# A change to a kernel

A Trainium2 kernel in raw Bass. Each change is traced through the code before it is run; then its result is given, and at the end why.

## The inputs

From the reference program:

~~~python
kernel_name = 'mk_gnn_resnorm_d4_gnn_r8_1d918b'
~~~

The reference program's inputs, by name, type and shape:

~~~text
x: float32 [12500, 64]
src: int32 [200000]
dst: int32 [200000]
edge_attr_32: float32 [200000, 32]
edge_type_16: int32 [200000]
L0_gnn_W1: float32 [64, 256]
L0_gnn_b1: float32 [256]
L0_gnn_W2: float32 [256, 64]
L0_gnn_b2: float32 [64]
L1_gnn_mW1: float32 [160, 128]
L1_gnn_mb1: float32 [128]
L1_gnn_mW2: float32 [128, 64]
L1_gnn_mb2: float32 [64]
L1_gnn_uW1: float32 [128, 128]
L1_gnn_ub1: float32 [128]
L1_gnn_uW2: float32 [128, 64]
L1_gnn_ub2: float32 [64]
L2_gnn_Wl1: float32 [64, 128]
L2_gnn_Wr1: float32 [64, 128]
L2_gnn_b1: float32 [128]
L2_gnn_gamma1: float32 [128]
L2_gnn_beta1: float32 [128]
L2_gnn_Wl2: float32 [128, 64]
L2_gnn_Wr2: float32 [128, 64]
L2_gnn_b2: float32 [64]
L3_gnn_weight: float32 [16, 64, 64]
~~~

## The kernel

This version passes the check below. Parts that the changes do not touch are left out, as marked.

~~~python
from contextlib import ExitStack
import concourse.bass as bass
from concourse import mybir
from concourse.alu_op_type import AluOpType as ALU
F32 = mybir.dt.float32
I32 = mybir.dt.int32
I16 = mybir.dt.int16
ACT = mybir.ActivationFunctionType
AX = mybir.AxisListType
N = 12500
E = 200000
D = 64
H = 128
DE = 32
R = 16
P = 128
GROUP = 8
SUPER = GROUP * P
SLOTS = 4
SUPERS = -(-E // (SUPER * SLOTS)) * SLOTS
TURNS = SUPERS // SLOTS
CHUNKS = SUPERS * GROUP
UNIT = 250
HALF = UNIT // 2
UNITS = N // UNIT
WIN = P - DE
NPAD = N + P + 44
LAYERS = 5
LN_EPS = 1e-5
# ... lines 30 to 36 stand in the diff
               uW1, ub1, uW2, ub2, Wl1, Wr1, sb1, gamma, beta, Wl2, Wr2, sb2, Wrel, out):
    ctx = ExitStack()
    with ctx:
        def sb(name, shape, dt=F32):
            return ctx.enter_context(nc.sbuf_tensor(name, shape, dt))
# ... lines 42 to 50 left out
        dst_rows = dram("dst_rows", [1, (SUPERS + 2) * SUPER], I16)
        X = sb("X", [P, 2 * UNITS, D + 1])
        AGG = sb("AGG", [P, NPAD])
        HT = sb("HT", [P, N])
        INV = sb("INV", [P, 2 * UNITS])
        SRC = sb("SRC", [P, CHUNKS + SLOTS * GROUP], I32)
        IDX3 = sb("IDX3", [P, CHUNKS + SLOTS * GROUP], I32)
        DREL = sb("DREL", [P, SUPERS + 1, GROUP])
        FIRST = sb("FIRST", [P, SUPERS + 2])
        FIRSTP = sb("FIRSTP", [P, SUPERS + 2])
        FIRST_I = sb("FIRST_I", [1, SUPERS + 2], I32)
        WINS_I = sb("WINS_I", [1, SUPERS + 2], I32)
        DONE_I = sb("DONE_I", [1, TURNS + 1], I32)
        IDXB = sb("IDXB", [P, SLOTS, GROUP], I32)
        G = sb("G", [P, SLOTS, GROUP, P])
        OH = sb("OH", [P, 2, GROUP, WIN])
        DCUR = sb("DCUR", [P, GROUP])
        FCUR = sb("FCUR", [P, 1])
        MIXT = HT[:, 0:2 * SUPER].rearrange("p (b e) -> p b e", b=2)
        o = 2 * SUPER
        MIXW = HT[:, o:o + 2 * H].rearrange("p (b n) -> p b n", b=2)
        o += 2 * H
        MOREW = HT[0:WIN, o:o + H]
        o += H
        HID = HT[:, o:o + 2 * SUPER].rearrange("p (b e) -> p b e", b=2)
        o += 2 * SUPER
        DROW = HT[0:WIN, o:o + SUPER].bitcast(I16).rearrange("p (b e) -> p b e", b=2)
        o += SUPER
# ... lines 79 to 85 left out
        FA = sb("FA", [1, 2, SUPERS])
        IOTA = sb("IOTA", [P, P])
        PIOTA = sb("PIOTA", [P, 1])
        IDENT = sb("IDENT", [P, P])
        ONES = sb("ONES", [P, HALF])
        ZERO = sb("ZERO", [P, UNIT])
# ... lines 92 to 113 left out
        Z = sb("Z", [P, UNIT])
        XU = sb("XU", [P, 2, D + 1])
        IU = sb("IU", [P, 2])
        XT = sb("XT", [D + 1, UNIT])
        POS = sb("POS", [P, 2 * UNIT])
        NEG = sb("NEG", [P, 2 * UNIT])
        HB = POS[:, 0:UNIT]
        Y = sb("Y", [P, 2, H])
        Y2 = sb("Y2", [P, 2, H])
        XS = sb("XS", [P, 2, D])
        ST6 = sb("ST6", [P, 2, 6])
        MV = sb("MV", [P, 2, 2])
# ... lines 126 to 128 left out
        RS = sb("RS", [P, 2])
        STG = sb("STG", [P, 2, R * D])
        GH = STG[:, 0, 0:2 * H].rearrange("p (a c) -> p a c", a=2)
        MM = STG[:, 0, 0:2 * SUPERS]
        MR = STG[:, 1, 0:2 * SUPERS]
        BST = sb("BST", [P, UNITS, 6])
        BMV = sb("BMV", [P, 2])
        BT = sb("BT", [P, 4])
# ... lines 137 to 151 stand in the diff
        x_loaded = sem("x_loaded")
        loaded = sem("loaded")
        agg_zero = sem("agg_zero")
# ... lines 155 to 164 left out
        added = sem("added")
        pool_go, act_go, dve_go = sem("pool_go"), sem("act_go"), sem("dve_go")
# ... lines 167 to 171 left out
        hotT_ready = sem("hotT_ready")
# ... lines 173 to 178 left out
        staged = [sem(f"staged{p}") for p in range(LAYERS)]
        cleared = [sem(f"cleared{p}") for p in range(LAYERS)]
# ... lines 181 to 185 left out
        x_kept = [sem(f"x_kept{p}") for p in range(LAYERS)]
# ... lines 187 to 189 left out
        l0_hidden, l0_pos, l0_neg = sem("l0_hidden"), sem("l0_pos"), sem("l0_neg")
        l0_exp, l0_elu = sem("l0_exp"), sem("l0_elu")
# ... lines 192 to 195 left out
        l2_flipped, l2_kept, l2_stats = sem("l2_flipped"), sem("l2_kept"), sem("l2_stats")
        bn_step, bn_var, bn_root, bn_ready = sem("bn_step"), sem("bn_var"), sem("bn_root"), sem("bn_ready")
# ... lines 198 to 201 left out
        early = [
# ... lines 203 to 206 left out
            (MIXW[WIN:P, 0, :], mW1[2 * D:2 * D + DE, :]), (MIXW[WIN:P, 1, :], mW1[2 * D:2 * D + DE, :]),
            (mw2T[:, :], mW2T), (mb2c[:, :], mb2), (u1[0:D, :], uW1[0:D, :]), (uw1b[:, :], uW1[D:2 * D, :]),
            (GROW[:, :], gamma.rearrange("h o -> o h").to_broadcast([P, H])),
# ... lines 210 to 214 left out
        def rows_of(tab, u):
            return tab[bass.ds(u * UNIT, UNIT), :].rearrange("(a p) c -> p a c", p=HALF)
        def within(at):
            return nc.s_assert_within(at, 0, N)
# ... lines 219 to 240 left out
        def _(sp):
            for h in range(SLOTS):
                sp.dma_start(IDXB[:, h, :], src_c[:, h * GROUP:(h + 1) * GROUP]).then_inc(idx_staged[h], 16)
            sp.dma_start(DI, dst_c).then_inc(x_in, 16)
            sp.dma_start(SRC[:, 0:CHUNKS], src_c).then_inc(src_in, 16)
            sp.dma_start(AGG[0:D, 0:N], xT).then_inc(loaded, 16)
# ... lines 247 to 250 left out
            sp.dma_start(near_tab[N:N + P, :], ZERO[:, 0:H]).then_inc(rows_out, 16)
            sp.dma_start(near_tab[N + P:NPAD, :], ZERO[0:NPAD - N - P, 0:H]).then_inc(rows_out, 16)
            sp.wait_ge(prep, ROWS_READY)
            sp.dma_start(dst_rows[0, 0:SUPERS * SUPER].rearrange("(p c) -> p c", p=P), DST16).then_inc(rows_out, 16)
            sp.dma_start(dst_rows[0, SUPERS * SUPER:].rearrange("(p c) -> p c", p=P),
                         ZERO[:, 0:GROUP].bitcast(I16)).then_inc(rows_out, 16)
            def stream(s, b):
                w0 = sp.value_load(FIRST_I[0:1, bass.ds(s, 1)], min_val=0, max_val=N)
                sp.dma_start(MIXT[WIN:P, b, :], efT[:, bass.ds(s * SUPER, SUPER)]).then_inc(ef_in[b], 16)
                sp.dma_start(DROW[:, b, :], dst_rows[:, bass.ds(s * SUPER, SUPER)].to_broadcast([WIN, SUPER]))\
                  .then_inc(ef_in[b], 16)
                sp.dma_start(MIXW[0:WIN, b, :], near_tab[bass.ds(w0, WIN), :]).then_inc(ef_in[b], 16)
                n = sp.value_load(WINS_I[0:1, bass.ds(s, 1)], min_val=1, max_val=P + 4)
                with sp.If(n > 1):
# ... lines 265 to 270 left out
                    sp.sem_inc(sp_go, 1)
# ... lines 272 to 275 left out
            for p in range(LAYERS):
                numbers = IDX3 if p == 4 else SRC
                if p == 4:
                    sp.wait_ge(prep, TABLES_READY)
                for h in range(SLOTS if p else 0):
                    sp.wait_ge(gathered[h], 16 * GROUP * TURNS * p)
                    sp.wait_ge(idx_staged[h], 16 * (TURNS + 1) * p)
                    sp.dma_start(IDXB[:, h, :], numbers[:, h * GROUP:(h + 1) * GROUP]).then_inc(idx_staged[h], 16)
                if p == 1:
                    sp.wait_ge(rows_out, ROWS_OUT)
                    sp.wait_ge(prep, TABLES_READY)
# ... lines 287 to 289 left out
                with sp.Fori(0, TURNS) as i:
                    for h in range(SLOTS):
                        sp.wait_ge(gathered[h], slot_gathered(p, i))
                        sp.sem_inc(sp_go, 1)
                        sp.dma_start(IDXB[:, h, :], numbers[:, bass.ds(i * (SLOTS * GROUP) + (SLOTS + h) * GROUP, GROUP)])\
                          .then_inc(idx_staged[h], 16)
                        if p == 1:
                            sp.wait_ge(pre_done, i * SLOTS + (h + 2))
                            sp.sem_inc(sp_go, 1)
# ... lines 299 to 303 left out
        def _(pool):
            nc.gpsimd.memset(SRC[:, CHUNKS:], 0).then_inc(const_pool, 1)
            nc.gpsimd.memset(IDX3[:, CHUNKS:], 0).then_inc(const_pool, 1)
            nc.gpsimd.iota(IOTA[:, :], [[1, P]], base=0, channel_multiplier=0,
                           allow_small_or_imprecise_dtypes=True).then_inc(const_pool, 1)
            nc.gpsimd.iota(PIOTA[:, :], [[0, 1]], base=0, channel_multiplier=1,
                           allow_small_or_imprecise_dtypes=True).then_inc(const_pool, 1)
            def gathers(p, i, h):
# ... lines 312 to 314 left out
                else:
                    pool.wait_ge(summed, i * SLOTS + (SUPERS * p + h + 1))
                pool.sem_inc(pool_go, 1)
                for j in range(GROUP):
                    pool.indirect_dma_start(
                        out=G[:, h, j, 0:tabs[p].shape[1]], out_offset=None, in_=tabs[p],
                        in_offset=bass.IndirectOffsetOnAxis(ap=IDXB[:, h, j:j + 1], axis=0),
                    ).then_inc(gathered[h], 16)
            tabs = [x, far_tab, x2_tab, h_tab, rel_tab]
            for p in range(LAYERS):
# ... lines 325 to 333 left out
                if p == 0:
                    for h in range(SLOTS):
                        gathers(0, 0, h)
                        if h == 0:
                            pool.wait_ge(prep, SPANS_READY)
                            nc.gpsimd.partition_all_reduce(MR, MM, P, RMAX).then_inc(spans_out, 1)
                    start = 1
                with pool.Fori(start, TURNS) as i:
                    for h in range(SLOTS):
# ... lines 343 to 348 stand in the diff
            def flip_copy(p, u):
                m = D + 1 if p == 1 else D
                act.wait_ge(flipped[p], u + 1)
                nc.scalar.activation(XT[0:m, :], PT[0:m, :], ACT.Copy).then_inc(flip_copied[p], 1)
            def tile_free(p, u):
# ... lines 354 to 366 stand in the diff
                    flip_copy(0, u)
                    tile_free(0, u)
                    act.wait_ge(l0_maps, u + 1)
                    nc.scalar.activation(STG[0:HALF, :, 0:2 * H], NA[0:HALF, :].rearrange("p (a c) -> p a c", a=2),
                                         ACT.Copy).then_inc(l0_maps_copied, 1)
                    act.wait_ge(l0_maps_copied, u + 1)
# ... lines 373 to 378 stand in the diff
                    act.wait_ge(l1_hidden, u + 1)
                    nc.scalar.activation(POS[:, 0:UNIT], NA[:, 0:UNIT], ACT.Relu, bias=ub1c[:, 0:1])\
                        .then_inc(l1_relu, 1)
                if stage == 3:
                    root(1, u)
# ... lines 384 to 389 stand in the diff
                    act.wait_ge(l2_products, u + 1)
                    for a in range(2):
                        last = nc.scalar.activation(Y2[0:HALF, a, :], NA[0:HALF, a * H:(a + 1) * H], ACT.Copy,
                                                    scale=IU[0:HALF, a:a + 1])
                    last.then_inc(l2_scaled, 1)
                    root(2, u)
                if stage == 3:
                    act.wait_ge(h_ready, u + 1)
                    act.dma_start(rows_of(h_tab, u), GH[0:HALF, :, :]).then_inc(stored[2], 16)
                    act.wait_ge(l2_flipped, u + 1)
                    act.sem_inc(act_go, 1)
# ... lines 401 to 406 stand in the diff
                    act.wait_ge(l3_products, u + 1)
                    for a in range(2):
                        last = nc.scalar.activation(Y2[0:HALF, a, 0:D], NB[0:HALF, a * D:(a + 1) * D], ACT.Copy,
                                                    scale=IU[0:HALF, a:a + 1])
                    last.then_inc(l3_scaled, 1)
# ... lines 412 to 415 left out
                if stage == 3:
                    flip_copy(3, u)
                    tile_free(3, u)
                    for a in range(2):
                        for k in (2 * a, 2 * a + 1):
                            c = slice(k % 2 * 512, k % 2 * 512 + 512)
                            act.wait_ge(l3_map, u * 4 + (k + 1))
                            nc.scalar.activation(STG[0:HALF, a, c], PH[a][0:HALF, c], ACT.Copy)\
                                .then_inc(l3_map_copied, 1)
                        act.wait_ge(l3_map_copied, u * 4 + (2 * a + 2))
# ... lines 426 to 431 stand in the diff
                    act.wait_ge(x_new[4], u + 1)
                    act.dma_start(rows_of(out, u), XS[0:HALF, :, :]).then_inc(stored[4], 16)
# ... lines 434 to 437 left out
            for p in range(LAYERS):
                act.sem_inc(stored[p], STORE[p])
            act.wait_ge(zero_ready, 1)
            nc.scalar.copy(AGG[D:P, 0:N].rearrange("p (u n) -> p u n", n=UNIT),
                           ZERO[D:P, :].unsqueeze(1).to_broadcast([P - D, UNITS, UNIT])).then_inc(agg_zero, 1)
            nc.scalar.copy(AGG[:, N:NPAD], ZERO[:, 0:NPAD - N]).then_inc(agg_zero, 1)
            act.wait_ge(loaded, ALL_LOADED)
# ... lines 445 to 451 stand in the diff
                    act.wait_ge(bn_ready, 1)
                    act.wait_ge(stored[2], all_stored(2))
                with act.Fori(0, TURNS) as i:
                    turn_units = units_of_turn(act, i)
                    for h in range(SLOTS):
                        if p == 1:
                            act.wait_ge(mixed, i * SLOTS + (SLOTS + h + 1))
                            nc.scalar.activation(HID[:, h % 2, :], HID[:, h % 2, :], ACT.Relu).then_inc(relu_done, 1)
# ... lines 460 to 467 stand in the diff
        @block.vector
        def _(dve):
            step = [0]
            def link(ins):
                step[0] += 1
                ins.then_inc(prep, 1)
                dve.wait_ge(prep, step[0])
# ... lines 475 to 477 left out
            nc.vector.memset(ZERO[:, :], 0.0).then_inc(zero_ready, 1)
            dve.wait_ge(x_in, 16)
            link(nc.vector.tensor_copy(DF, DI))
            DFv = DF.rearrange("p (s j) -> p s j", j=GROUP)
            link(nc.vector.tensor_reduce(MM[:, 0:SUPERS], DFv, AX.X, ALU.max))
            link(nc.vector.tensor_reduce(MR[:, 0:SUPERS], DFv, AX.X, ALU.min))
            link(nc.vector.tensor_scalar_mul(MM[:, SUPERS:], MR[:, 0:SUPERS], -1.0))
            link(nc.vector.memset(FIRST[:, SUPERS:], 0.0))
# ... lines 486 to 491 stand in the diff
            link(nc.vector.tensor_scalar(FIRSTP[:, :], FIRST[:, :], PIOTA[:, 0:1], None, ALU.add))
            link(nc.vector.tensor_copy(FIRST_I[:, :], FIRST[0:1, :]))
            link(nc.vector.tensor_tensor(DREL[:, 0:SUPERS, :], DFv,
                                         FIRST[:, 0:SUPERS].unsqueeze(2).to_broadcast([P, SUPERS, GROUP]),
                                         ALU.subtract))
            link(nc.vector.tensor_copy(DREL[:, SUPERS, :], DREL[:, 0, :]))
            assert WIN == 3 * 32 and N // 32 < 512
            link(nc.vector.tensor_tensor(FA[:, 0, 0:SUPERS], MR[0:1, 0:SUPERS], FIRST[0:1, 0:SUPERS], ALU.subtract))
            wins = WINS_I[:, 0:SUPERS]
            link(nc.vector.tensor_copy(wins, FA[:, 0, 0:SUPERS]))
            link(nc.vector.tensor_single_scalar(wins, wins, 5, ALU.logical_shift_right))
            link(nc.vector.tensor_scalar(wins, wins, 171.0, None, ALU.mult))
            link(nc.vector.tensor_single_scalar(wins, wins, 9, ALU.logical_shift_right))
            link(nc.vector.tensor_scalar(wins, wins, 1.0, None, ALU.add))
            link(nc.vector.memset(FA[:, :, :], float(N)))
            link(nc.vector.tensor_reduce(FA[:, 0, 0:TURNS], FIRST[0:1, 0:SUPERS].rearrange("p (i h) -> p i h", h=SLOTS),
                                         AX.X, ALU.min))
            a = 0
            for k in (1, 2, 4, 8, 16, 32):
                link(nc.vector.tensor_tensor(FA[:, 1 - a, 0:TURNS], FA[:, a, 0:TURNS], FA[:, a, k:k + TURNS], ALU.min))
                a = 1 - a
            link(nc.vector.tensor_scalar(FA[:, 1 - a, 0:TURNS], FA[:, a, 0:TURNS], -(UNIT - 1) / 2, 1.0 / UNIT,
                                         ALU.add, ALU.mult))
            link(nc.vector.tensor_scalar_max(FA[:, a, 0:TURNS], FA[:, 1 - a, 0:TURNS], 0.0))
            link(nc.vector.tensor_copy(DONE_I[:, 1:], FA[:, a, 0:TURNS]))
            link(nc.vector.memset(DONE_I[:, 0:2], 0))
            dve.wait_ge(rows_in, 16)
            link(nc.vector.tensor_copy(DST16, T1))
            assert step[0] == ROWS_READY, step[0]
            dve.wait_ge(products, 1)
            link(nc.vector.tensor_copy(mu[:, :], NA[:, 0:H]))
            link(nc.vector.tensor_copy(u1[D:D + 1, :], NB[0:1, 0:H]))
            dve.wait_ge(agg_zero, 2)
            dve.sem_inc(mixed, SLOTS)
# ... lines 526 to 538 stand in the diff
            far = dve.alloc_register("dve_far")
            steps = dve.alloc_register("dve_steps")
            more = dve.alloc_register("dve_more")
            for reg in (far, steps, more):
                dve.reg_mov(reg, 0)
            def far_link(ins):
                ins.then_inc(far_step, 1)
# ... lines 546 to 561 stand in the diff
                with dve.If(n > 1):
                    w0 = dve.value_load(FIRST_I[0:1, bass.ds(s, 1)], min_val=0, max_val=N)
                    dve.wait_ge(added, s + (SUPERS * p + 2))
                    far_link(nc.vector.tensor_scalar(DCUR[:, :], targets(s), 0.0, None, ALU.add))
                    with dve.Fori(1, n) as it:
                        far_link(nc.vector.tensor_scalar(DCUR[:, :], DCUR[:, :], -float(WIN), None, ALU.add))
# ... lines 568 to 582 stand in the diff
                    dve.wait_ge(pre_done, t + 2)
                    far_link(nc.vector.tensor_scalar(FCUR[:, :], FIRSTP[:, bass.ds(t, 1)], 0.0, None, ALU.add))
                    with dve.Fori(1, n) as it:
                        dve.reg_add(more, more, 1)
                        dve.wait_ge(more_done, dve.snap(more))
                        far_link(nc.vector.tensor_scalar(FCUR[:, :], FCUR[:, :], float(WIN), None, ALU.add))
                        nc.vector.tensor_scalar(MIXT[0:WIN, b, :], DROW[:, b, :], FCUR[0:WIN, 0:1], None,
                                                ALU.is_equal).then_inc(more_hot, 1)
                    dve.wait_ge(more_done, dve.snap(dve.snap(more) + 1))
                    dve.sem_inc(dve_go, 1)
            def move(dst, src_):
                return nc.vector.tensor_scalar(dst, src_, 1.0, None, ALU.mult)
            def steps_of(p, u, before=0):
                count = [before]
                def run(*instructions):
                    count[0] += 1
                    instructions[-1].then_inc(chain[p], 1)
                    dve.wait_ge(chain[p], u * CHAIN[p] + count[0])
# ... lines 601 to 616 stand in the diff
                dve.sem_inc(dve_go, 1)
                run(nc.vector.bn_aggr(MV[0:HALF, 0, :], ST6[0:HALF, 0, :]),
                    nc.vector.bn_aggr(MV[0:HALF, 1, :], ST6[0:HALF, 1, :]))
                nc.vector.tensor_scalar(VE[0:HALF, :], MV[0:HALF, :, 1], LN_EPS, None, ALU.add).then_inc(var_ready[p], 1)
# ... lines 621 to 624 left out
                for a_ in range(2):
                    last = nc.vector.tensor_scalar(XS[0:HALF, a_, :], Y[0:HALF, a_, 0:D], MV[0:HALF, a_, 0:1],
                                                   RS[0:HALF, a_:a_ + 1], ALU.subtract, ALU.mult)
                last.then_inc(x_new[p], 1)
                if p < 4:
                    dve.wait_ge(x_new[p], u + 1)
                    move(X[0:HALF, bass.ds(u * 2, 2), 0:D], XS[0:HALF, :, :]).then_inc(x_kept[p], 1)
            def inverse_norm(p, u, run, w, n, k):
                y = Y[0:HALF, :, 0:w]
                run(nc.vector.tensor_tensor(Y2[0:HALF, :, 0:w], y, y, ALU.mult))
                run(nc.vector.tensor_reduce(SS[0:HALF, :], Y2[0:HALF, :, 0:w], AX.X, ALU.add))
                nc.vector.tensor_scalar(VE[0:HALF, :], SS[0:HALF, :], NORM_FLOOR_SQ, None, ALU.max)\
                  .then_inc(var_ready[p], 1)
                dve.wait_ge(root_ready[p], u * n + (k + 1))
                run(nc.vector.reciprocal(RS[0:HALF, :], SQ[0:HALF, :]))
# ... lines 640 to 648 stand in the diff
                    for a_ in range(2):
                        last = nc.vector.tensor_scalar(NEG[:, a_ * UNIT:(a_ + 1) * UNIT],
                                                       NA[:, a_ * UNIT:(a_ + 1) * UNIT],
                                                       b1c[:, a_:a_ + 1], 0.0, ALU.add, ALU.min)
                    last.then_inc(l0_neg, 1)
                    degree = NB[0:HALF, 508:510]
                    move(X[0:HALF, bass.ds(u * 2, 2), D], degree)
                    run(nc.vector.tensor_scalar(IU[0:HALF, :], degree, 1.0, None, ALU.max))
                    run(nc.vector.reciprocal(SS[0:HALF, :], IU[0:HALF, :]))
# ... lines 658 to 664 stand in the diff
                    dve.wait_ge(y_ready[0], u + 1)
                    run(nc.vector.tensor_tensor(Y[0:HALF, :, 0:D], halves(NB[0:HALF, 0:2 * D]), XU[0:HALF, :, 0:D],
                                                ALU.add))
# ... lines 668 to 675 stand in the diff
                    run(nc.vector.tensor_tensor(Y[0:HALF, :, 0:D], halves(NB[0:HALF, 0:2 * D]), XU[0:HALF, :, 0:D],
                                                ALU.add))
# ... lines 678 to 685 stand in the diff
                    run(nc.vector.tensor_tensor(Y[0:HALF, :, :], halves(NB[0:HALF, 0:2 * H], H), Y2[0:HALF, :, :],
                                                ALU.add))
                    inverse_norm(2, u, run, H, 1, 0)
                    for a_ in range(2):
                        last = nc.vector.tensor_scalar(Y2[0:HALF, a_, :], Y[0:HALF, a_, :], RS[0:HALF, a_:a_ + 1],
                                                       None, ALU.mult)
                    last.then_inc(l2_normed, 1)
# ... lines 693 to 699 stand in the diff
                    dve.wait_ge(l2_kept, u + 1)
                    dve.sem_inc(dve_go, 1)
                    nc.vector.bn_stats(BST[:, bass.ds(u, 1), :].rearrange("p a c -> p (a c)"), NA[:, 0:UNIT])\
                      .then_inc(l2_stats, 1)
            def batch_norm():
                dve.wait_ge(l2_stats, UNITS)
                nc.vector.bn_aggr(BMV[:, :], BST[:, :, :].rearrange("p u c -> p (u c)")).then_inc(bn_step, 1)
                dve.wait_ge(bn_step, 1)
                nc.vector.tensor_scalar(BT[:, 0:1], BMV[:, 1:2], BN_EPS, None, ALU.add).then_inc(bn_var, 1)
                dve.wait_ge(bn_root, 1)
                nc.vector.reciprocal(BT[:, 2:3], BT[:, 1:2]).then_inc(bn_step, 1)
                dve.wait_ge(bn_step, 2)
                nc.vector.tensor_tensor(BSC[:, :], BT[:, 2:3], gam[:, :], ALU.mult).then_inc(bn_step, 1)
                dve.wait_ge(bn_step, 3)
                nc.vector.tensor_tensor(BT[:, 3:4], BMV[:, 0:1], BSC[:, :], ALU.mult).then_inc(bn_step, 1)
                nc.vector.tensor_tensor(BC[:, 0:1], BMV[:, 0:1], gam[:, :], ALU.mult).then_inc(bn_step, 1)
                nc.vector.tensor_tensor(BC[:, 1:2], BT[:, 1:2], bet[:, :], ALU.mult).then_inc(bn_step, 1)
                dve.wait_ge(bn_step, 6)
                nc.vector.tensor_tensor(BC[:, 2:3], BC[:, 1:2], BC[:, 0:1], ALU.subtract).then_inc(bn_step, 1)
# ... lines 719 to 738 stand in the diff
                    run(nc.vector.tensor_tensor(Y[0:HALF, :, 0:D], halves(NA[0:HALF, 0:2 * D]), Y2[0:HALF, :, 0:D],
                                                ALU.add))
                    add_normed(run, 0)
                    dve.sem_inc(dve_go, 1)
                if stage == 2:
                    run, done = steps_of(3, u, 5)
                    add_normed(run, 1)
# ... lines 746 to 753 stand in the diff
                    run(nc.vector.tensor_tensor(Y[0:HALF, :, 0:D], halves(NB[0:HALF, 0:2 * D]), XU[0:HALF, :, 0:D],
                                                ALU.add))
                    layer_norm(4, u, run)
                    done()
            node = [node0, node1, node2, node3, node4]
            for p in range(LAYERS):
# ... lines 760 to 767 stand in the diff
                    more_hot_T(0, 0)
                with dve.Fori(0, TURNS) as i:
                    turn_units = units_of_turn(dve, i)
                    for h in range(SLOTS):
                        if p == 1:
# ... lines 773 to 775 left out
                            nc.vector.tensor_tensor(HID[:, h % 2, :], PH[h % 2][:, :],
                                                    G[:, h, :, :].rearrange("p j c -> p (j c)"), ALU.add)\
                              .then_inc(mixed, 1)
# ... lines 779 to 798 stand in the diff
                    batch_norm()
        @block.tensor
        def _(pe):
            def mm(dst, lhsT, rhs, start=True, stop=True):
                return nc.tensor.matmul(dst, lhsT, rhs, start=start, stop=stop, skip_group_check=True)
            def with_bias(dst, lhsT, rhs, bias):
                mm(dst, lhsT, rhs, stop=False)
                return mm(dst, ONES[0:1, 0:HALF], bias, start=False)
            def half(a):
                return slice(a * HALF, (a + 1) * HALF)
            pe.sem_inc(more_done, 1)
            pe.sem_inc(pre_done, 1)
            pe.wait_ge(loaded, ALL_LOADED)
            mm(NA[:, 0:H], mw2T[:, :], uw1b[:, :])
            mm(NB[0:1, 0:H], mb2c[:, :], uw1b[:, :]).then_inc(products, 1)
            pe.wait_ge(prep, PREP_READY)
            pe.sem_inc(pe_go, 1)
            far = pe.alloc_register("pe_far")
            more = pe.alloc_register("pe_more")
            for reg in (far, more):
                pe.reg_mov(reg, 0)
# ... lines 820 to 830 stand in the diff
                    pe.wait_ge(bn_relu, i * SLOTS + (h + 1))
                else:
                    pe.wait_ge(gathered[h], i * (16 * GROUP) + 16 * GROUP * (TURNS * p + 1))
                with pe.If(n > 1):
                    with pe.Fori(1, n) as it:
# ... lines 836 to 840 left out
                    pe.sem_inc(pe_go, 1)
                sum_window(p, h, m).then_inc(summed, 1)
            def pre(t, b, uses, first=False):
                n = pe.value_load(WINS_I[0:1, bass.ds(t, 1)], min_val=1, max_val=P + 4)
                pe.wait_ge(ef_in[b], uses * 48)
                pe.wait_ge(hotT_ready, t + 1)
                if not first:
                    pe.wait_ge(mixed, t + (SLOTS - 1))
                pe.sem_inc(pe_go, 1)
                for j in range(GROUP):
                    c = slice(j * P, (j + 1) * P)
                    last = mm(PH[b][:, c], MIXT[:, b, c], MIXW[:, b, :], j % 4 == 0, j % 4 == 3)
                last.then_inc(pre_done, 1)
                with pe.If(n > 1):
                    with pe.Fori(1, n) as it:
# ... lines 856 to 860 left out
                        for j in range(GROUP):
                            c = slice(j * P, (j + 1) * P)
                            last = mm(PH[b][:, c], MIXT[0:WIN, b, c], MOREW, False, j % 4 == 3)
                        last.then_inc(more_done, 1)
            def flip(p, tile, m):
                for a in range(2):
                    last = mm(PT[0:m, half(a)], tile[0:HALF, a, 0:m], IDENT[0:HALF, 0:HALF])
                last.then_inc(flipped[p], 1)
            def node0(u, stage):
                if stage == 1:
                    pe.wait_ge(staged[0], u + 1)
                    for a in range(2):
                        mm(NA[:, a * UNIT:(a + 1) * UNIT], w1[:, a * H:(a + 1) * H], Z[0:D, :])
                        last = mm(NB[0:HALF, 508 + a:509 + a], Z[D:D + 1, half(a)], ONES[D:D + 1, 0:1])
                    last.then_inc(l0_hidden, 1)
                if stage == 2:
                    pe.wait_ge(l0_elu, u + 1)
                    for a in range(2):
                        dst = NB[0:HALF, a * D:(a + 1) * D]
                        mm(dst, NEG[:, half(a)], w2[:, 0, :], stop=False)
                        mm(dst, NEG[:, UNIT + a * HALF:UNIT + (a + 1) * HALF], w2[:, 1, :], False, False)
                        last = mm(dst, ONES[0:1, 0:HALF], b2r, False)
                    last.then_inc(y_ready[0], 1)
                if stage == 3:
# ... lines 885 to 887 left out
                    for a in range(2):
                        last = with_bias(NA[0:HALF, a * 2 * H:(a + 1) * 2 * H], XT[0:D, half(a)], wfn[:, :], mb1r)
                    last.then_inc(l0_maps, 1)
                    pe.wait_ge(l0_maps_copied, u + 1)
                    pe.sem_inc(pe_go, 1)
            def node1(u, stage):
                if stage == 1:
                    pe.wait_ge(staged[1], u + 1)
                    flip(1, XU, D + 1)
                if stage == 2:
                    pe.wait_ge(flip_copied[1], u + 1)
                    mm(NA[:, 0:UNIT], u1[:, :], XT[:, :], stop=False)
                    mm(NA[:, 0:UNIT], mu[:, :], Z[:, :], False).then_inc(l1_hidden, 1)
                if stage == 3:
                    pe.wait_ge(l1_relu, u + 1)
                    for a in range(2):
                        last = with_bias(NB[0:HALF, a * D:(a + 1) * D], POS[:, half(a)], uw2[:, :], ub2r)
                    last.then_inc(y_ready[1], 1)
            def node2(u, stage):
                if stage == 1:
                    pe.wait_ge(staged[2], u + 1)
                    flip(2, XU, D)
                if stage == 2:
                    pe.wait_ge(flip_copied[2], u + 1)
                    for a in range(2):
                        mm(NA[0:HALF, a * H:(a + 1) * H], Z[0:D, half(a)], wl1[:, :])
                        last = with_bias(NB[0:HALF, a * H:(a + 1) * H], XT[0:D, half(a)], wr1[:, :], sb1r)
                    last.then_inc(l2_products, 1)
                if stage == 3:
                    pe.wait_ge(l2_normed, u + 1)
                    for a in range(2):
                        last = mm(NA[:, half(a)], Y2[0:HALF, a, :], IDENT[0:HALF, 0:HALF])
                    last.then_inc(l2_flipped, 1)
            def batch_norm_row():
                pe.wait_ge(bn_ready, 1)
                mm(NA[:, 0:H], BC[:, 2:3].to_broadcast([P, P]), IDENT[:, :]).then_inc(bn_rows, 1)
            def node3(u, stage):
                if stage == 1:
                    pe.wait_ge(staged[3], u + 1)
                    pe.wait_ge(l3_hot, u + 1)
                    for a in range(2):
                        mm(NB[0:HALF, a * D:(a + 1) * D], Z[:, half(a)], wl2[:, :])
                        last = with_bias(NA[0:HALF, a * D:(a + 1) * D], HB[:, half(a)], wr2[:, :], sb2r)
                    last.then_inc(l3_products, 1)
                if stage == 3:
# ... lines 933 to 935 left out
                    for k in range(4):
                        c = slice(k % 2 * 512, k % 2 * 512 + 512)
                        mm(PH[k // 2][0:HALF, c], XT[0:D, half(k // 2)], wrel[:, c]).then_inc(l3_map, 1)
            def node4(u, stage):
                if stage == 1:
                    pe.wait_ge(staged[4], u + 1)
                    for a in range(2):
                        last = mm(NB[0:HALF, a * D:(a + 1) * D], Z[0:D, half(a)], IDENT[0:D, 0:D])
                    last.then_inc(y_ready[4], 1)
            node = [node0, node1, node2, node3, node4]
            for p in range(LAYERS):
# ... lines 947 to 949 left out
                with pe.Fori(0, TURNS) as i:
                    turn_units = units_of_turn(pe, i)
                    for h in range(SLOTS):
                        n = pe.value_load(WINS_I[0:1, bass.ds(i * SLOTS + h, 1)], min_val=1, max_val=P + 4)
# ... lines 954 to 958 left out
                units(pe, left, UNITS, node[p])
                if p == 2:
                    batch_norm_row()
def kernel(x, src, dst, edge_attr_32, edge_type_16, L0_gnn_W1, L0_gnn_b1, L0_gnn_W2, L0_gnn_b2,
# ... lines 963 to 968 left out
    def padded(a, last, fill):
        a = np.asarray(a)
        out = np.full(a.shape[:-1] + (last,), fill, a.dtype)
# ... lines 972 to 998 left out
~~~

## The check

Each version is built for the chip and then run in the instruction-level simulator with its race detector on. The run must end, and the outputs must be finite and agree with the reference within bounds. A version can fail by a data race, a semaphore race, a deadlock, NaN or inf, wrong values, a read of memory that it has not written, or a refusal by the build. The simulator fills memory that was never written with NaN and refuses most reads of bytes that still belong to an earlier tile.

## Change 1, to the kernel above

~~~diff
--- before.py
+++ after.py
@@ -30,7 +30,7 @@
 BN_EPS = 1e-5
 NORM_FLOOR_SQ = 1e-24
 RMAX = bass.bass_isa.ReduceOp.max
-SPANS_READY, ROWS_READY, PREP_READY, TABLES_READY = 5, 31, 33, 35
+SPANS_READY, ROWS_READY, PREP_READY, TABLES_READY = 5, 33, 35, 38
 ROWS_OUT = 4 * 16
 CHAIN = [6, 4, 4, 12, 4]
 def gnn_kernel(nc, x, xT, src_c, dst_c, dst_r, type_c, efT, W1, b1, W2, b2, mW1, mb1, mW2T, mb2,
@@ -137,15 +137,19 @@
         BSC = sb("BSC", [P, 1])
         BSH = sb("BSH", [P, 1])
         BC = sb("BC", [P, 3])
-        CROW = sb("CROW", [P, H])
         GROW = sb("GROW", [P, H])
         def pb(name, shape):
             return ctx.enter_context(nc.psum_tensor(name, shape, F32))
         PH = [pb("PH0", [P, SUPER]), pb("PH1", [P, SUPER])]
-        PAG = [pb("PAG0", [P, 512]), pb("PAG1", [P, 512])]
+        PAG = pb("PAG", [P, 512])
+        CONST = pb("CONST", [P, 512])
         NA = pb("NA", [P, 512])
         NB = pb("NB", [P, 512])
         PT = NB[:, 256:256 + UNIT]
+        IOTA_P = CONST[:, 0:WIN]
+        PIOTA_P = CONST[:, WIN:WIN + 1]
+        CROW_P = CONST[:, P:P + H]
+        GROW_P = CONST[:, 2 * P:2 * P + H]
         x_in = sem("x_in")
         src_in = sem("src_in")
         rows_in = sem("rows_in")
@@ -343,6 +347,18 @@
                         gathers(p, i, h)
         @block.scalar
         def _(act):
+            def copy(dst, src_):
+                return nc.scalar.activation(dst, src_, ACT.Copy)
+            def fetch(p, u, m):
+                copy(Z[0:m, :], AGG[0:m, bass.ds(u * UNIT, UNIT)])
+                if p in (2, 3):
+                    copy(IU[0:HALF, :], INV[0:HALF, bass.ds(u * 2, 2)])
+                last = copy(XU[0:HALF, :, :] if p else XU[0:HALF, :, 0:D],
+                            X[0:HALF, bass.ds(u * 2, 2), :] if p else X[0:HALF, bass.ds(u * 2, 2), 0:D])
+                last.then_inc(staged[p], 1)
+                act.wait_ge(staged[p], u + 1)
+                act.sem_inc(act_go, 1)
+                copy(AGG[:, bass.ds(u * UNIT, UNIT)], ZERO[:, :]).then_inc(cleared[p], 1)
             def root(p, u, n=1, k=0):
                 act.wait_ge(var_ready[p], u * n + (k + 1))
                 nc.scalar.activation(SQ[0:HALF, :], VE[0:HALF, :], ACT.Sqrt).then_inc(root_ready[p], 1)
@@ -354,13 +370,16 @@
                 act.wait_ge(stored[p], u * STORE[p] + STORE[p])
                 act.sem_inc(act_go, 1)
             def node0(u, stage):
+                if stage == 0:
+                    fetch(0, u, D + 1)
                 if stage == 1:
                     act.wait_ge(l0_neg, u + 1)
                     for a in range(2):
                         last = nc.scalar.activation(POS[:, a * UNIT:(a + 1) * UNIT], NA[:, a * UNIT:(a + 1) * UNIT],
                                                     ACT.Relu, bias=b1c[:, a:a + 1])
                     last.then_inc(l0_pos, 1)
-                    nc.scalar.activation(NEG[:, :], NEG[:, :], ACT.Exp).then_inc(l0_exp, 1)
+                    act.wait_ge(l0_pos, u + 1)
+                    nc.scalar.activation(NA[:, 0:2 * UNIT], NEG[:, :], ACT.Exp).then_inc(l0_exp, 1)
                 if stage == 2:
                     root(0, u)
                 if stage == 3:
@@ -373,6 +392,8 @@
                     act.dma_start(rows_of(far_tab, u), STG[0:HALF, :, 0:H]).then_inc(stored[0], 16)
                     act.dma_start(rows_of(near_tab, u), STG[0:HALF, :, H:2 * H]).then_inc(stored[0], 16)
             def node1(u, stage):
+                if stage == 0:
+                    fetch(1, u, H)
                 if stage == 1:
                     flip_copy(1, u)
                 if stage == 2:
@@ -384,6 +405,8 @@
                     act.wait_ge(x_new[1], u + 1)
                     act.dma_start(rows_of(x2_tab, u), XS[0:HALF, :, :]).then_inc(stored[1], 16)
             def node2(u, stage):
+                if stage == 0:
+                    fetch(2, u, D)
                 if stage == 1:
                     flip_copy(2, u)
                 if stage == 2:
@@ -401,6 +424,7 @@
                     nc.scalar.activation(HT[:, bass.ds(u * UNIT, UNIT)], NA[:, 0:UNIT], ACT.Copy).then_inc(l2_kept, 1)
             def node3(u, stage):
                 if stage == 0:
+                    fetch(3, u, H)
                     nc.scalar.activation(HB, HT[:, bass.ds(u * UNIT, UNIT)], ACT.Relu,
                                          bias=BSH[:, 0:1], scale=BSC[:, 0:1]).then_inc(l3_hot, 1)
                 if stage == 1:
@@ -426,6 +450,8 @@
                         act.dma_start(rel_tab[bass.ds(u * (UNIT * R) + a * (HALF * R), HALF * R), :]
                                       .rearrange("(p r) d -> p (r d)", r=R), STG[0:HALF, a, :]).then_inc(stored[3], 16)
             def node4(u, stage):
+                if stage == 0:
+                    fetch(4, u, D)
                 if stage == 2:
                     root(4, u)
                 if stage == 3:
@@ -445,7 +471,10 @@
             act.dma_start(X[0:HALF, :, 0:D], x.rearrange("(a p) c -> p a c", p=HALF)).then_inc(x_loaded, 16)
             act.wait_ge(prep, TABLES_READY)
             act.sem_inc(act_go, 1)
+            act.wait_ge(x_loaded, 16)
             for p in range(LAYERS):
+                if p and p != 3:
+                    act.wait_ge(x_kept[p - 1], UNITS)
                 if p == 2:
                     act.wait_ge(ef_in[1], 48 * (SUPERS // 2 + 1))
                 if p == 3:
@@ -460,8 +489,12 @@
                         if p == 3:
                             act.wait_ge(bn_shifted, i * SLOTS + (h + 1))
                             nc.scalar.activation(G[:, h, :, :], G[:, h, :, :], ACT.Relu).then_inc(bn_relu, 1)
+                        if h == 0:
+                            act.wait_ge(added, i * SLOTS + (SUPERS * p + 2))
+                            act.sem_inc(act_go, 1)
                         stage_of_turn(act, turn_units, node[p], h)
                 left = first_left(act)
+                act.wait_ge(added, SUPERS * (p + 1) + 2)
                 units(act, left, UNITS, node[p])
                 if p == 2:
                     batch_norm_root()
@@ -486,6 +519,8 @@
             assert step[0] == SPANS_READY
             dve.wait_ge(const_pool, 4)
             link(nc.vector.tensor_scalar(IDENT[:, :], IOTA[:, :], PIOTA[:, 0:1], None, ALU.is_equal))
+            link(nc.vector.tensor_copy(IOTA_P, IOTA[:, 0:WIN]))
+            link(nc.vector.tensor_copy(PIOTA_P, PIOTA[:, :]))
             dve.wait_ge(spans_out, 1)
             link(nc.vector.memset(WINS_I[:, SUPERS:], 1))
             link(nc.vector.tensor_scalar_mul(FIRST[:, 0:SUPERS], MR[:, SUPERS:], -1.0))
@@ -526,13 +561,14 @@
             dve.sem_inc(added, 2)
             assert step[0] == PREP_READY, step[0]
             def one_hot(b, d):
-                return nc.vector.tensor_tensor(OH[:, b, :, :], IOTA[:, 0:WIN].unsqueeze(1).to_broadcast([P, GROUP, WIN]),
+                return nc.vector.tensor_tensor(OH[:, b, :, :], IOTA_P.unsqueeze(1).to_broadcast([P, GROUP, WIN]),
                                                d.unsqueeze(2).to_broadcast([P, GROUP, WIN]), ALU.is_equal)
             def targets(s):
                 return DREL[:, bass.ds(s, 1), :].rearrange("p a j -> p (a j)")
             one_hot(0, targets(0)).then_inc(onehot_ready, 1)
             dve.wait_ge(src_in, 16)
             dve.wait_ge(loaded, ALL_LOADED)
+            link(nc.vector.tensor_copy(GROW_P, GROW[:, :]))
             link(nc.vector.tensor_scalar(DI, SRC[:, 0:CHUNKS], float(R), None, ALU.mult))
             link(nc.vector.tensor_tensor(IDX3[:, 0:CHUNKS], IDX3[:, 0:CHUNKS], DI, ALU.add))
             assert step[0] == TABLES_READY, step[0]
@@ -546,16 +582,15 @@
                 dve.reg_add(steps, steps, 1)
                 dve.wait_ge(far_step, dve.snap(steps))
                 dve.sem_inc(dve_go, 1)
-            def add_window(b, m, at):
+            def add_window(m, at):
                 dst = AGG[0:m, bass.ds(at, WIN)]
-                return nc.vector.tensor_tensor(dst, dst, PAG[b][0:m, 0:WIN], ALU.add)
-            def add_super(p, s, h, m):
-                b = h % 2
+                return nc.vector.tensor_tensor(dst, dst, PAG[0:m, 0:WIN], ALU.add)
+            def add_super(p, s, m):
                 w0 = dve.value_load(FIRST_I[0:1, bass.ds(s, 1)], min_val=0, max_val=N)
                 n = dve.value_load(WINS_I[0:1, bass.ds(s, 1)], min_val=1, max_val=P + 4)
                 dve.wait_ge(summed, s + (SUPERS * p + SLOTS + 1))
                 dve.wait_ge(added, s + (SUPERS * p + 2))
-                add_window(b, m, w0).then_inc(added, 1)
+                add_window(m, w0).then_inc(added, 1)
             def far_super(p, s, h, m):
                 b = h % 2
                 n = dve.value_load(WINS_I[0:1, bass.ds(s, 1)], min_val=1, max_val=P + 4)
@@ -568,15 +603,16 @@
                         one_hot(b, DCUR[:, :]).then_inc(far_hot, 1)
                         dve.reg_add(far, far, 1)
                         dve.wait_ge(far_summed, dve.snap(far))
-                        far_link(add_window(b, m, within(w0 + it * WIN)))
+                        far_link(add_window(m, within(w0 + it * WIN)))
                     one_hot(b, targets(s)).then_inc(far_hot, 1)
             def hot_T(t, b, uses, first=False):
                 dve.wait_ge(ef_in[b], uses * 48)
                 if not first:
                     dve.wait_ge(pre_done, t)
                 dve.sem_inc(dve_go, 1)
-                nc.vector.tensor_scalar(MIXT[0:WIN, b, :], DROW[:, b, :], FIRSTP[0:WIN, bass.ds(t, 1)], None,
-                                        ALU.is_equal).then_inc(hotT_ready, 1)
+                nc.vector.scalar_tensor_tensor(MIXT[0:WIN, b, :], DROW[:, b, :], FIRST[0:WIN, bass.ds(t, 1)],
+                                               PIOTA_P[0:WIN, :].to_broadcast([WIN, SUPER]),
+                                               ALU.subtract, ALU.is_equal).then_inc(hotT_ready, 1)
             def more_hot_T(t, b):
                 n = dve.value_load(WINS_I[0:1, bass.ds(t, 1)], min_val=1, max_val=P + 4)
                 with dve.If(n > 1):
@@ -601,16 +637,6 @@
                 def done():
                     assert count[0] == CHAIN[p], (p, count[0])
                 return run, done
-            def fetch(p, u, m):
-                move(Z[0:m, :], AGG[0:m, bass.ds(u * UNIT, UNIT)])
-                if p in (2, 3):
-                    move(IU[0:HALF, :], INV[0:HALF, bass.ds(u * 2, 2)])
-                last = move(XU[0:HALF, :, :] if p else XU[0:HALF, :, 0:D],
-                            X[0:HALF, bass.ds(u * 2, 2), :] if p else X[0:HALF, bass.ds(u * 2, 2), 0:D])
-                last.then_inc(staged[p], 1)
-                dve.wait_ge(staged[p], u + 1)
-                nc.vector.tensor_scalar(AGG[:, bass.ds(u * UNIT, UNIT)], ZERO[:, :], 0.0, None, ALU.add)\
-                  .then_inc(cleared[p], 1)
             def layer_norm(p, u, run, n=1, k=0):
                 run(nc.vector.bn_stats(ST6[0:HALF, 0, :], Y[0:HALF, 0, 0:D]),
                     nc.vector.bn_stats(ST6[0:HALF, 1, :], Y[0:HALF, 1, 0:D]))
@@ -640,9 +666,6 @@
             def halves(t, w=D):
                 return t.rearrange("p (a c) -> p a c", c=w)
             def node0(u, stage):
-                if stage == 0:
-                    dve.wait_ge(x_loaded, 16)
-                    fetch(0, u, D + 1)
                 if stage == 1:
                     run, done = steps_of(0, u)
                     dve.wait_ge(l0_hidden, u + 1)
@@ -658,7 +681,7 @@
                     move(INV[0:HALF, bass.ds(u * 2, 2)], SS[0:HALF, :])
                     dve.wait_ge(l0_pos, u + 1)
                     dve.wait_ge(l0_exp, u + 1)
-                    nc.vector.scalar_tensor_tensor(NEG[:, :], NEG[:, :], -1.0, POS[:, :], ALU.add, ALU.add)\
+                    nc.vector.scalar_tensor_tensor(NEG[:, :], NA[:, 0:2 * UNIT], -1.0, POS[:, :], ALU.add, ALU.add)\
                       .then_inc(l0_elu, 1)
                 if stage == 2:
                     run, done = steps_of(0, u, 2)
@@ -668,8 +691,6 @@
                     layer_norm(0, u, run)
                     done()
             def node1(u, stage):
-                if stage == 0:
-                    fetch(1, u, H)
                 if stage == 3:
                     run, done = steps_of(1, u)
                     dve.wait_ge(y_ready[1], u + 1)
@@ -678,8 +699,6 @@
                     layer_norm(1, u, run)
                     done()
             def node2(u, stage):
-                if stage == 0:
-                    fetch(2, u, D)
                 if stage == 2:
                     run, done = steps_of(2, u)
                     dve.wait_ge(l2_scaled, u + 1)
@@ -693,7 +712,7 @@
                     dve.wait_ge(l2_normed, u + 1)
                     dve.wait_ge(stored[2], u * STORE[2] + STORE[2])
                     nc.vector.tensor_tensor(GH[0:HALF, :, :], Y2[0:HALF, :, :],
-                                            GROW[0:HALF, :].unsqueeze(1).to_broadcast([HALF, 2, H]), ALU.mult)\
+                                            GROW_P[0:HALF, :].unsqueeze(1).to_broadcast([HALF, 2, H]), ALU.mult)\
                       .then_inc(h_ready, 1)
                     done()
                 if stage == 3:
@@ -719,20 +738,18 @@
                 nc.vector.tensor_scalar(wl2[:, :], wl2[:, :], BT[:, 2:3], None, ALU.mult).then_inc(bn_step, 1)
                 nc.vector.tensor_tensor(BSH[:, :], bet[:, :], BT[:, 3:4], ALU.subtract).then_inc(bn_ready, 1)
                 dve.wait_ge(bn_rows, 1)
-                move(CROW[:, :], NA[:, 0:H]).then_inc(bn_step, 1)
+                move(CROW_P, NA[:, 0:H]).then_inc(bn_step, 1)
                 dve.wait_ge(bn_step, 9)
             def shift(p, i, h):
                 rows_ = G[:, h, :, :]
                 dve.wait_ge(gathered[h], slot_gathered(p, i))
-                nc.vector.tensor_tensor(rows_, rows_, CROW[:, :].unsqueeze(1).to_broadcast([P, GROUP, H]), ALU.add)\
+                nc.vector.tensor_tensor(rows_, rows_, CROW_P.unsqueeze(1).to_broadcast([P, GROUP, H]), ALU.add)\
                   .then_inc(bn_shifted, 1)
             def node3(u, stage):
                 def add_normed(run, k):
                     inverse_norm(3, u, run, D, 3, k)
                     run(*[nc.vector.scalar_tensor_tensor(Y[0:HALF, a_, 0:D], Y[0:HALF, a_, 0:D], RS[0:HALF, a_:a_ + 1],
                                                          XU[0:HALF, a_, 0:D], ALU.mult, ALU.add) for a_ in range(2)])
-                if stage == 0:
-                    fetch(3, u, H)
                 if stage == 1:
                     run, done = steps_of(3, u)
                     dve.wait_ge(l3_scaled, u + 1)
@@ -746,8 +763,6 @@
                     layer_norm(3, u, run, 3, 2)
                     done()
             def node4(u, stage):
-                if stage == 0:
-                    fetch(4, u, D)
                 if stage == 2:
                     run, done = steps_of(4, u)
                     dve.wait_ge(y_ready[4], u + 1)
@@ -760,8 +775,6 @@
                 m = (D + 1, H, D, H, D)[p]
                 if p:
                     dve.wait_ge(cleared[p - 1], UNITS)
-                    if p != 3:
-                        dve.wait_ge(x_kept[p - 1], UNITS)
                     dve.sem_inc(dve_go, 1)
                 if p == 1:
                     hot_T(0, 0, 1, first=True)
@@ -779,20 +792,17 @@
                         if p == 3:
                             shift(p, i, h)
                         if h:
-                            add_super(p, i * SLOTS + (h - 1), h - 1, m)
+                            add_super(p, i * SLOTS + (h - 1), m)
                         else:
                             with dve.If(i > 0):
-                                add_super(p, nc.s_assert_within(i * SLOTS - 1, 0, SUPERS - 1), SLOTS - 1, m)
+                                add_super(p, nc.s_assert_within(i * SLOTS - 1, 0, SUPERS - 1), m)
                         far_super(p, i * SLOTS + h, h, m)
                         one_hot((h + 1) % 2, targets(i * SLOTS + (h + 1))).then_inc(onehot_ready, 1)
                         if p == 1:
                             more_hot_T(i * SLOTS + (h + 1), (h + 1) % 2)
-                        if h == 0:
-                            dve.wait_ge(added, i * SLOTS + (SUPERS * p + 2))
-                            dve.sem_inc(dve_go, 1)
                         stage_of_turn(dve, turn_units, node[p], h)
                 left = first_left(dve)
-                add_super(p, SUPERS - 1, SLOTS - 1, m)
+                add_super(p, SUPERS - 1, m)
                 dve.wait_ge(added, SUPERS * (p + 1) + 2)
                 units(dve, left, UNITS, node[p])
                 if p == 2:
@@ -820,11 +830,11 @@
             def sum_window(p, h, m):
                 msg = HID[:, h % 2, :].rearrange("p (j c) -> p j c", j=GROUP) if p == 1 else G[:, h, :, :]
                 for j in range(GROUP):
-                    last = mm(PAG[h % 2][0:m, 0:WIN], msg[:, j, 0:m], OH[:, h % 2, j, :], j == 0, j == GROUP - 1)
+                    last = mm(PAG[0:m, 0:WIN], msg[:, j, 0:m], OH[:, h % 2, j, :], j == 0, j == GROUP - 1)
                 return last
             def sum_super(p, i, h, n, m):
                 pe.wait_ge(onehot_ready, i * SLOTS + (SUPERS * p + h + 1))
-                pe.wait_ge(added, i * SLOTS + (SUPERS * p + h + 1))
+                pe.wait_ge(added, i * SLOTS + (SUPERS * p + h + 2))
                 if p == 1:
                     pe.wait_ge(relu_done, i * SLOTS + (h + 1))
                 elif p == 3:
~~~

### Trace

1. Hunks in order.
 - Constants: `prep` thresholds become 33, 35 and 38.
 - Buffers: SBUF `CROW` goes. `PAG` becomes one bank, and a `CONST` bank is cut into `IOTA_P`, `PIOTA_P`, `CROW_P` and `GROW_P`.
 - Scalar block: `copy` and `fetch` (Z, IU, XU, AGG, `staged`, `cleared`). Stage 0 of all five nodes calls `fetch`. Exp writes NA after a wait on `l0_pos`. New waits on `x_loaded`, `x_kept` and `added`.
 - Vector block: three new `link` copies, `one_hot` from `IOTA_P`, single-bank `add_window`, `hot_T` as `scalar_tensor_tensor`, and no `fetch`. The ELU reads NA. GROW and CROW are read from PSUM. The `x_kept` and `added` waits leave.
 - Tensor block: `sum_window` into `PAG`, with the `added` threshold one higher.

2. `prep` counts. Two links (`IOTA_P`, `PIOTA_P`) come after `SPANS_READY` (5) and before the assert on `ROWS_READY`: 31+2 = 33. PREP: 33+2 = 35. TABLES: the old two links plus the `GROW_P` link give 35+3 = 38. All three agree.

3. PSUM space. A bank holds 512 fp32. PH0 and PH1 take 2 banks each, and PAG, CONST, NA and NB one each: 8 of 8. Columns in CONST are 0:96, 96:97, 128:256 and 256:384, all disjoint. SBUF only shrinks.

4. Who touches CONST? Writers are Vector copies: `IOTA_P` and `PIOTA_P` after `dve.wait_ge(const_pool, 4)`, `GROW_P` after `dve.wait_ge(loaded, ALL_LOADED)`, and `CROW_P` after `bn_rows`. Readers are `one_hot`, `hot_T`, `shift` and node2, all Vector. Each write precedes its first read with a `link` or a `bn_step` wait. One engine uses the bank, so no collision with another is possible.

5. Operand legality. The Trainium skill's PSUM page says a Vector instruction may take at most one tensor input from PSUM. `one_hot`: `IOTA_P` with SBUF `d`. `hot_T`: DROW in SBUF, `PIOTA_P` in PSUM, and FIRST a pointer scalar. ELU: NA with POS. `shift`: G with `CROW_P`. node2: Y2 with `GROW_P`. Each has one. PSUM writes are fp32. GpSimd still writes IOTA and PIOTA only in SBUF.

6. `hot_T` values. Old: DROW == FIRST + partition. New: (DROW − FIRST) == partition. These are integers far below 2^24, so the result is identical. `more_hot_T` still uses FIRSTP, which is still computed.

7. Single PAG: can the sum for super s overwrite PAG before super s−1 is added? `added` starts at 2. PE waits `added >= s + 2` (plus 196p), reached when supers 0..s−1 are in. s=0: 2, met at once. s=1: 3, after add 0. s=195: 197, after add 194. Layer 1, s=0: 198, after the trailing `add_super(p, SUPERS - 1, m)`. The add waits `summed >= s + 5`, from a starting offset unchanged by the diff. So write and read alternate.

8. Does that tighter wait close a cycle? Vector slot s does `mixed` or `shift` for s, then add s−1, which needs sum s−1. PE's sum s−1 needs add s−2, done in Vector slot s−1, and relu s−1, whose input came from Vector slot s−1. PE then enters sum s needing add s−1, which precedes Vector's stage work in slot s. No ring forms, whichever way the unprinted PE slot lines order `pre` and `sum_super`.

9. Far path. PE waits `added >= s+2` before `pe.If(n > 1)`, so far sums start with PAG free. Vector adds each via `far_link`, which waits, before the next `one_hot(...).then_inc(far_hot, 1)`. PE's waits there are left out and untouched. This path used one buffer per super already.

10. `fetch` on Scalar: is AGG complete and free of concurrent adds? At h=0 Scalar waits `added >= 4i + 196p + 2`, so supers below 4i are in; far adds of 4i−1 precede its `added` increment. Vector may now run `far_super(4i)` and later adds while Scalar copies and clears, which the old placement on Vector prevented. Do they overlap? DONE_I[i+1] is the suffix minimum of FIRST from turn i on (doublings to 32 reach 64 turns, TURNS = 49), rounded down to units. Windows start at FIRST and run upward, so turn i and later touch only columns at or above that bound. The body of `units_of_turn` is left out; the table's layout shows units below the bound. Leftovers wait `SUPERS * (p + 1) + 2`. Columns are disjoint. The next layer's adds wait `cleared[p-1] >= UNITS`.

11. Copy then clear on one engine. The AGG clear follows `act.wait_ge(staged[p], u + 1)`, attached to the last copy in a strict FIFO queue. IU, read later as `scale=` by Scalar, was copied before that same increment, so the stale-operand hazard is covered.

12. Overwriting Z and XU for the next unit. Readers must be behind something Scalar has waited on.
 - Layer 0: Z by PE up to `l0_hidden`, then `l0_neg`; XU by Vector before `var_ready`, which `root` awaits.
 - Layer 1: Z up to `l1_hidden`; XU by `flipped` and by Vector before `var_ready`.
 - Layer 2: `flipped`, `l2_products`.
 - Layer 3: `l3_products`; the last XU read in `add_normed(run, 1)` precedes the layer norm's `var_ready`. Scalar's root lines there are partly left out and unchanged.
 - Layer 4: `y_ready` leads to `var_ready`.
 All closed.

13. X and INV reads. Layer 0 waits `x_loaded`. Layers 1, 2 and 4 wait `x_kept[p-1] >= UNITS`; layer 3 rests on layer 2's wait, as layer 2 has no `layer_norm`. The degree column and INV were written earlier in Vector order, ahead of `l0_elu`. In layer 0 `fetch` reads columns 0:D while Vector writes column D, so they are disjoint.

14. Exp into NA. Scalar's relu read of NA is behind `l0_pos`; Vector's min read is behind `l0_neg`. Meanwhile Vector reads degree from NB, another bank. The ELU waits `l0_exp`, and PE rewrites NA only at `l0_maps`, after `l0_elu` and the layer norm. A starting matmul overwrites Scalar's data. Exp's argument is at most 0, so it stays finite.

15. Scalar stalls. At h=0 its relu for 4i is issued before the new `added` wait, and add 4i−1 needs only relu 4i−1. `fetch` waits only on itself. The `x_kept` wait at layer start depends on Vector work whose Scalar inputs are already issued.

16. Weighing. No printed line yields a failure. The riskiest new access is Scalar's clear of AGG beside Vector's adds, closed by the DONE_I bound and `act.wait_ge(added, i * SLOTS + (SUPERS * p + 2))`. Left-out helpers leave some doubt. The forecast is a pass.

Verdict before the run: it passes the check (chance of passing: 87 in 100).

### Result

The version failed with a data race.

~~~text
PsumBankConflict: PSUM bank conflict (core 0): PE WRITE(NA) and the earlier DVE READ(NA) both use PSUM bank 6, partitions 0-31, and nothing orders them: the earlier instruction is DVE instruction #3308 and engine PE is only synchronized with DVE instructions through #3305.
Prior Instruction I-5332 : DVE BNStats out=[dt.float32@BST_set:R[DVE_tmp_5337][[300, 128], [1, 6]]] in=[dt.float32@NA_set:[[512, 128], [1, 250]]]  update:S[l2_stats]++1
Current Instruction I-8349 :  PE Matmult wait:S[flip_copied2]>=R[PE_tmp_8343] out=[dt.float32@NA_set:[[512, 125], [1, 128]]] in=[dt.float32@wl1_set:[[128, 64], [1, 128]], dt.float32@Z_set:[[250, 64], [1, 125]]] start_tensor_calc=True stop_tensor_calc=True tile_size=(64, 128) tile_position=(0, 0) 
~~~

## Trying a fix

The message pairs Vector's `bn_stats` of `NA[:, 0:UNIT]` in node2 stage 3, which increments `l2_stats`, with PE's matmul from `Z` and `wl1` in stage 2, which waits on `flip_copied[2]`. Both use bank 6, and PE knows Vector only through #3305, short of #3308. Formerly `fetch` ran on Vector, so `staged[2]` for unit u followed `bn_stats` of u-1. The change moved `fetch` to Scalar. Scalar passes `l2_kept`, fetches u and flips it without hearing of that read. Step 12 followed only Z and XU. PE must await u increments of `l2_stats` before writing NA; a wait there leaves the fetch and flip free. Other NA and NB reads precede `l0_neg`, `l0_elu` or an awaited `var_ready`; the `CROW_P` copy precedes `bn_shifted`.

~~~diff
--- before.py
+++ after.py
@@ -920,4 +920,5 @@
                 if stage == 2:
                     pe.wait_ge(flip_copied[2], u + 1)
+                    pe.wait_ge(l2_stats, u)
                     for a in range(2):
                         mm(NA[0:HALF, a * H:(a + 1) * H], Z[0:D, half(a)], wl1[:, :])
~~~

For unit u the wait counts exactly the reads of units 0 to u-1; unit 0 passes at once. The next increment needs this unit's products, so it is ordered after the wait. The old kernel had the same dependence through `staged[2]`, so no new cycle arises. Scalar's later NA read follows PE's matmul and is covered too. No count or space changes. The remaining risk is another lost ordering in layers 3 or 4 or in a left-out line. Chance of passing: 87 in 100.

The patched version passed the check.

The run confirms that PE's missing order after `bn_stats` was the only fault the check caught; it does not show what a chip does, since the patched version was not run on one. The patch cures the fault. It gives up the overlap of unit u's products with the statistics of unit u-1, and keeps `fetch` on Scalar. No other printed place needs mending: PE's first writes after the `mu` and `u1` copies wait for `prep`. For layer 3 this rests on Scalar's `root` lines, which are partly left out.

## Why change 1 failed

The rule is on the Trainium skill's PSUM page: two engines in one bank and quadrant at once collide, whatever bytes they touch. Before the change, Vector's in-order `fetch` carried its earlier read to PE through `staged`, `flipped` and `flip_copied`. Inside the turn loop, Scalar's `added` wait at h == 0 should cover the previous turn's read, so the pair likely lies in two units of one turn.

On a chip the result could be wrong, by a collision or by statistics read from overwritten data; not run.

The trace in hindsight. No step visited NA in layer 2. Step 12, "Overwriting Z and XU for the next unit", followed only the buffers that `fetch` writes and ended "All closed". Step 14 followed NA only in layer 0. It was assumed that moving `fetch` affected only its own operands, though `staged[p]` also stood for everything Vector had issued earlier.

The removed `last.then_inc(staged[p], 1)` in the Vector block, set beside the printed `bn_stats` on NA, would have shown it. The only printed wait on `l2_stats` was `batch_norm`'s `dve.wait_ge(l2_stats, UNITS)`, on Vector itself. Step 12's layer 2 entry, "`flipped`, `l2_products`", names no wait after `bn_stats`.

Step 16's "No printed line yields a failure" is false for that reason. The counts in steps 2, 3 and 7 recount correctly, and the patched version's pass is consistent with the other closures.

To carry over. When a block that raises a semaphore moves to another engine, list every earlier access of the old engine which that increment ordered for its waiters, PSUM reads such as `bn_stats` on NA included. For each one that a later access can conflict with, find another chain of waits that still orders the two, or add a wait.
